# A change to a kernel

A Trainium2 kernel in raw Bass. Each change is traced through the code before it is run; then its result is given, and at the end why.

## The inputs

The reference program's inputs, by name, type and shape:

~~~text
x: float32 [64, 32, 256]
cond_2048: float32 [64, 256]
L0_cond_ada_w: float32 [256, 1536]
L0_cond_ada_b: float32 [1536]
L0_cond_qkv_w: float32 [256, 6144]
L0_cond_qkv_b: float32 [6144]
L0_cond_out_w: float32 [2048, 256]
L0_cond_out_b: float32 [256]
L0_cond_ffn_w1: float32 [256, 1024]
L0_cond_ffn_b1: float32 [1024]
L0_cond_ffn_w2: float32 [1024, 256]
L0_cond_ffn_b2: float32 [256]
L1_cond_W_ih: float32 [256, 768]
L1_cond_W_hh: float32 [256, 768]
L1_cond_b_ih: float32 [768]
L1_cond_b_hh: float32 [768]
L2_cond_rms_weight: float32 [256]
L2_cond_Wk: float32 [256, 256]
L2_cond_Wo: float32 [256, 256]
L2_cond_ln_gamma: float32 [256]
L2_cond_ln_beta: float32 [256]
L3_cond_coupling: float32 [256, 256]
L3_cond_bias: float32 [256]
~~~

## The kernel

This version passes the check below. Parts that the changes do not touch are left out, as marked.

~~~python
import numpy as np
import concourse.bass as bass
from concourse import mybir
F32 = mybir.dt.float32
F32R = mybir.dt.float32r
BF16 = mybir.dt.bfloat16
ACT = mybir.ActivationFunctionType
ALU = mybir.AluOpType
AX = mybir.AxisListType
P = 128
B, T, D = 64, 32, 256
KC = D // P
TOK = B * T
NG = 4
GT = TOK // NG
GB = B // NG
NT = GT // P
BT = P // T
HEADS, DH = 16, 128
NU = 4
HU = HEADS // NU
INNER = HEADS * DH
MLP = 4 * D
MC = MLP // P
NBLK, BLK = 8, T // 8
DT, EPSILON, ALPHA, BETA, CLAMP = 0.01, 0.08, 0.7, 0.8, 20.0
LN_EPS = 1e-6
A_P = EPSILON * DT / 2
WARM_GRU, WARM_RK = 32, 20
VEC = {}
_at = 0
for _name, _n in (("ada_b", 12), ("qkv_b", 48), ("out_b", 2), ("ffn_b1", 8), ("ffn_b2", 2), ("b_ih", 6),
                  ("b_hh", 6), ("rms_w", 2), ("ln_gamma", 2), ("ln_beta", 2), ("l3_bias", 2)):
    VEC[_name] = _at
    _at += _n
NVEC = _at
SHIFT1, SCALE1, GATE1, SHIFT2, SCALE2, GATE2 = range(6)
SOFT = ("max", "sub", "sum", "recip", "norm", "tr0", "tr1", "tr2", "tr3")
GATE = ("gate0", "add0", "gate1", "add1")
GRU_DVE = ("pre_r", "pre_z", "r_bias", "n_base", "z_h", "r_hn", "pre_n", "zc_n", "h")
GRU_ACT = ("r", "z", "zc", "n")
GRU_PE = ("r", "z", "hn")
RK_ACT = ("tanh", "square")
RK_DVE = ("Z1", "w1", "B1", "e2", "q2",
          "Z2", "w2", "B2", "e3", "q3",
          "Z3", "w3", "R", "S2", "B3", "e4", "q4",
          "Z4", "S3", "w4", "B4", "S4", "p_raw", "p", "e1", "q_raw", "q")
RK_POOL = ("Ea", "M1", "Eb", "M2", "R1", "R1t", "S1", "M3")
def at(step, events, name):
    return step * len(events) + events.index(name) + 1
def build(nc, xT, cond, ada_w, qkv_w, out_w, ffn_w1, ffn_w2, w_ih, w_hh, wk, wo, coup, vecs, out):
    from contextlib import ExitStack
    ctx = ExitStack()
    base = (nc.sbuf_base + 127) // 128 * 128
    end = nc.sbuf_usable_end
    KB = 1024
    def place(name, shape, dtype, offset):
        size = (int(np.prod(shape[1:])) * (2 if dtype == BF16 else 4) + 31) // 32 * 32
        assert offset + size <= end, (name, offset + size, end)
        return nc.alloc_sbuf_tensor_at(name, shape, dtype, offset=offset), offset + size
    def row(at_, *tiles):
        made = []
        for name, shape, dtype in tiles:
            t, at_ = place(name, shape, dtype, at_)
            made.append(t)
        return (*made, at_)
    with ctx:
        x_all, ada, vec, cnd, ones, eps_t, gb, idle, perm = row(
            base, ("x_all", [P, KC, TOK], F32), ("ada", [P, 12, B], F32), ("vec", [P, NVEC], F32),
            ("cnd", [P, KC, B], F32), ("ones", [P, P], F32),
            ("eps_t", [P, 8], F32), ("gb", [P, 8], F32), ("idle", [P, P], BF16))
# ... lines 72 to 87 left out
        assert f_w <= a_w
        (xtb, xorig, fc, fsq, frs, gel, ysc, ih_raw, hh, ih_hi, ih_lo, wk_sb, wo_sb, cp, f_end) = row(
            a_w, ("xtb", [P, KC, T, B], F32), ("xorig", [P, KC, TOK], F32), ("fc", [P, KC, GT], F32),
            ("fsq", [P, KC, GT], F32), ("frs", [P, GT], F32), ("gel", [P, 2, GT], F32), ("ysc", [P, GT], F32),
            ("ih_raw", [P, KC, 3 * D], F32), ("hh", [P, KC, 3 * D], F32),
            ("ih_hi", [P, KC, 3 * D], F32R), ("ih_lo", [P, KC, 3 * D], F32R),
            ("wk_sb", [P, KC, D], F32), ("wo_sb", [P, KC, D], F32), ("cp", [P, KC, D], F32))
        (gi, y_hi, y_lo, ht, ar, az, rg, zg, zcg, ng, rb, nb, zh, rn, pn, zn, bhn, g_end) = row(
            perm, ("gi", [P, 6, T, B], F32), ("y_hi", [P, KC, TOK], F32R), ("y_lo", [P, KC, TOK], F32R),
            ("ht", [P, KC, B], F32), *[(n, [P, KC, B], F32) for n in (
                "ar", "az", "rg", "zg", "zcg", "ng", "rb", "nb", "zh", "rn", "pn", "zn", "bhn")])
        (yt, h_all, g_all, d_all, blk, keys, keys2, wqr, s_rs, s_sc, s_at, s_mx, s_wb, att, l_end) = row(
            perm, ("yt", [P, KC, T, B], F32), ("h_all", [P, KC, T, B], F32), ("g_all", [P, KC, T, B], F32),
            ("d_all", [P, KC, T + 1, B], F32),
            ("blk", [P, KC, NBLK, B], F32), ("keys", [P, KC, NBLK * B], F32), ("keys2", [P, KC, NBLK * B], F32),
            ("wqr", [P, KC, P], F32), ("s_rs", [P, NBLK * B], F32), ("s_sc", [P, NBLK, B], F32),
            ("s_at", [P, NBLK, B], F32), ("s_mx", [P, 2, B], F32), ("s_wb", [P, NBLK, B], F32),
            ("att", [P, KC, B], F32))
        assert g_end <= a_w and l_end <= a_w
        RKN = ("q", "th", "qsq", "w", "Bk", "Z", "e_a", "e_b", "e_c", "e_d", "M", "Mt", "Ea", "Eb", "R1", "R",
               "R1t", "S1", "S2", "S3", "S4", "pr", "p", "k_a", "k_b", "third", "qraw", "q2", "q3", "q4")
        rk = {}
        off = a_w + 16 * KB
        for n in RKN:
            rk[n], off = place("rk_" + n, [P, KC, B], F32, off)
        assert off <= a_w + 32 * KB
        ps = ctx.enter_context(nc.psum_tensor("ps", [P, 8, 512], F32))
        PJ = (0, 1)
        SB = 2
        OB = (3, 4)
        YB = (5, 6)
        TB = 7
        def sem(name):
            return ctx.enter_context(nc.semaphore(name))
# ... lines 122 to 128 left out
        proj_done, act_evac, dve_evac, scores_done, soft, exp_done = (sem(n) for n in (
            "proj_done", "act_evac", "dve_evac", "scores_done", "soft", "exp_done"))
        pv_done, ohi_done, olo_done, out_done, gate_done = (sem(n) for n in (
            "pv_done", "ohi_done", "olo_done", "out_done", "gate_done"))
        l2_pe, l2_dve, l2_act, l2_pool, m_hi_s, m_lo_s, fw_hi, fw_lo = (sem(n) for n in (
            "l2_pe", "l2_dve", "l2_act", "l2_pool", "m_hi_s", "m_lo_s", "fw_hi", "fw_lo"))
        up_done, gel_done, glo_done, down_done, fgate, ffn_out = (sem(n) for n in (
            "up_done", "gel_done", "glo_done", "down_done", "fgate", "ffn_out"))
        iw_hi, iw_lo, y_split, gi_mm, gi_act = (sem(n) for n in (
            "iw_hi", "iw_lo", "y_split", "gi_mm", "gi_act"))
        h0, gru_pe, gru_act, gru_dve, gru_out = (sem(n) for n in ("h0", "gru_pe", "gru_act", "gru_dve", "gru_out"))
        p_pe, p_dve, p_act, p_pool = (sem(n) for n in ("p_pe", "p_dve", "p_act", "p_pool"))
        rk_pe, rk_act, rk_dve, rk_pool, rk_mt, rk_out, rk0, stored = (sem(n) for n in (
            "rk_pe", "rk_act", "rk_dve", "rk_pool", "rk_mt", "rk_out", "rk0", "stored"))
        def col(name, i):
            return vec[:, VEC[name] + i:VEC[name] + i + 1]
        def ada_rows(which, g, c=None):
            lo = 2 * which
            bs = bass.ds(g * GB, GB) if not isinstance(g, int) else slice(g * GB, g * GB + GB)
            if c is not None:
                return ada[:, lo + c, bs].unsqueeze(2).to_broadcast([P, GB, T])
            return ada[:, lo:lo + 2, bs].unsqueeze(3).to_broadcast([P, KC, GB, T])
        def group(tile, g, c=None):
            ts = bass.ds(g * GT, GT) if not isinstance(g, int) else slice(g * GT, g * GT + GT)
            return tile[:, :, ts] if c is None else tile[:, c, ts]
        def by_batch(ap):
            return ap.rearrange("p (b t) -> p b t", t=T)
        counts_from_one = {"pe": (pv_done, out_done, down_done, gi_mm),
                           "act": (gel_done, gi_act),
                           "dve": (olo_done, gate_done, glo_done, fgate, gru_dve, rk_dve),
                           "pool": (ffn_out, gru_out, rk_out)}
        def start_counts(engine, name):
            for s in counts_from_one[name]:
                engine.sem_inc(s, 1)
        block = ctx.enter_context(nc.Block())
        @block.sync
        def _(sp):
            sp.dma_start(vec[:, :], vecs).then_inc(ld_v, 16)
            sp.dma_start(cnd[:, :, :], cond).then_inc(ld_v, 16)
            sp.dma_start(x_all[:, :, 0:GT], xT[:, :, 0:GT]).then_inc(ld_x0, 16)
            sp.dma_start(ada_sb[:, :, :], ada_w).then_inc(ld_ada, 16)
            sp.dma_start(BD[:, 0:12, :].rearrange("p a b -> p (a b)"), qkv_w[0, :, 0, :]).then_inc(ld_w[0], 16)
            sp.dma_start(stage[:, :, :].rearrange("p a b -> p (a b)"), qkv_w[0, :, 1, :]).then_inc(ld_w[1], 16)
            sp.dma_start(x_all[:, :, GT:TOK], xT[:, :, GT:TOK]).then_inc(ld_x, 16)
            n = 0
            for u in range(1, NU + 1):
                for kc in range(KC if u < NU else 0):
                    if n == 0:
                        sp.wait_ge(w_rdy, 2)
                    else:
                        sp.wait_ge(pool_w, 2 * n)
                    sp.dma_start(stage[:, :, :].rearrange("p a b -> p (a b)"),
                                 qkv_w[u, :, kc, :]).then_inc(ld_stage, 16)
                    n += 1
                sp.wait_ge(pool_w, 2 * n)
                sp.dma_start(stage[:, 0:2, :].rearrange("p a b -> p (a b)"),
                             out_w[:, HU * (u - 1) * D:HU * u * D]).then_inc(ld_stage, 16)
                n += 1
            sp.wait_ge(proj_done, 12 * NU * NG)
            sp.dma_start(f1_raw[:, :, :], ffn_w1).then_inc(ld_ffn, 16)
            sp.dma_start(f2_raw[:, :, :], ffn_w2).then_inc(ld_ffn, 16)
            sp.wait_ge(gate_done, 1 + len(GATE) * NG)
            sp.wait_ge(out_done, 1 + HEADS * NG)
            sp.dma_start(xorig[:, :, :], xT).then_inc(ld_late, 16)
            sp.dma_start(ih_raw[:, :, :], w_ih).then_inc(ld_late, 16)
            sp.dma_start(hh[:, :, :], w_hh).then_inc(ld_late, 16)
            sp.dma_start(wk_sb[:, :, :], wk).then_inc(ld_late, 16)
            sp.dma_start(wo_sb[:, :, :], wo).then_inc(ld_late, 16)
            sp.dma_start(cp[:, :, :], coup).then_inc(ld_late, 16)
            for i in range(4):
                sp.wait_ge(rk_out, 1 + 8 * (i + 1))
                sp.dma_start(out[:, :, 8 * i:8 * i + 8, :], xtb[:, :, 8 * i:8 * i + 8, :]).then_inc(stored, 16)
            sp.wait_ge(stored, 64)
        @block.tensor
        def _(pe):
            start_counts(pe, "pe")
            def three(out_, pairs, first=True, last=True):
                n = 3 * len(pairs)
                i = 0
                for lh, ll, rh, rl in pairs:
                    for lhsT, rhs in ((lh, rh), (ll, rh), (lh, rl)):
                        r = pe.matmul(out_, lhsT, rhs, start=first and i == 0, stop=last and i == n - 1)
                        i += 1
                return r
            def stat(src, s):
                for c in range(KC):
                    r = pe.matmul(ps[:, TB, :], ones[:, :], src[c], start=c == 0, stop=c == KC - 1)
                r.then_inc(s, 1)
            def ln_mean(g):
                if not isinstance(g, int) or g:
                    pe.wait_ge(ln_act, 2 * g)
                    pe.wait_ge(ld_x, 16)
                else:
                    pe.wait_ge(ld_x0, 16)
                stat([group(x_all, g, c) for c in range(KC)], ln_pe)
            def ln_var(g):
                pe.wait_ge(ln_act, 2 * g + 1)
                stat([sq[:, c, :] for c in range(KC)], ln_pe)
            def proj(n, ng, u, piece):
# ... lines 228 to 235 left out
                if p >= 2 or not (isinstance(n, int) and n == 0):
                    pe.wait_ge(act_evac if p % 2 == 0 else dve_evac, 6 * n + p // 2)
                o = ps[:, PJ[p % 2], :]
                if kind == "v":
# ... lines 240 to 247 left out
            def scores(n, h):
                pe.wait_ge(act_evac, 6 * n + h + 1)
                pe.wait_ge(dve_evac, 6 * n + h + 1)
                if h == 0 and not (isinstance(n, int) and n == 0):
                    pe.wait_ge(soft, len(SOFT) * (n - 1) + 2)
                for i in range(NT):
                    for j in range(BT):
                        t = slice(i * P + j * T, i * P + j * T + T)
                        r = pe.matmul(ps[j * T:j * T + T, SB, (i * HU + h) * T:(i * HU + h) * T + T],
                                      qk[:, 0, h % 2, t], qk[:, 1, h % 2, t], start=True, stop=True)
                r.then_inc(scores_done, 1)
            def pv(U, h):
                if h == 0:
                    pe.wait_ge(soft, len(SOFT) * (U + 1))
                    pe.wait_ge(act_evac, 6 * (U + 1))
                    pe.wait_ge(dve_evac, 6 * (U + 1))
                pe.wait_ge(olo_done, 1 + 4 * U + max(h - 1, 0))
                for i in range(NT):
                    r = pe.matmul(ps[:, OB[h % 2], i * P:i * P + P], V[:, i, h * DH:h * DH + DH],
                                  BD[:, i * HU + h, :], start=True, stop=True)
                r.then_inc(pv_done, 1)
            def head_sum(U, u, h, g):
                pe.wait_ge(olo_done, 1 + 4 * U + h + 1)
                if h == 0:
                    pe.wait_ge(pool_w, 6 * (u + 1) if u < 3 else 20)
                    if u == 0:
                        pe.wait_ge(gate_done, 1 + len(GATE) * g)
                k = HU * u + h
                for c in range(KC):
                    cs = slice(c * P, c * P + P)
                    r = three(ps[:, YB[c], :], [(wo_hi[:, k, cs], wo_lo[:, k, cs], o_hi[:, h % 2, :], o_lo[:, h % 2, :])],
                              first=k == 0, last=k == HEADS - 1)
                r.then_inc(out_done, 1)
# ... lines 281 to 290 left out
            FIRST = [("q", 0), ("k", 0), ("q", 1), ("k", 1), ("S", 0), ("q", 2), ("k", 2), ("S", 1), ("q", 3), ("k", 3),
                     ("S", 2), ("v", 0), ("S", 3), ("v", 1), ("v", 2), ("v", 3)]
            STEP = [("q", 0), ("k", 0), ("q", 1), ("k", 1), ("S", 0), ("q", 2), ("k", 2), ("S", 1), ("PV", 0), ("q", 3),
# ... lines 294 to 311 left out
            def attention(g, last):
                for u in range(NU):
                    U = NU * g + u
                    if not last and u == 0:
                        ln_mean(g + 1)
                    if not last and u == 1:
                        ln_var(g + 1)
                    run(STEP, U, u, g, not (last and u == NU - 1))
# ... lines 320 to 322 left out
            def l2_mean(g):
                if not isinstance(g, int) or g:
                    pe.wait_ge(l2_act, 2 * g)
                else:
                    pe.wait_ge(gate_done, 1 + len(GATE) * NG)
                    pe.wait_ge(ln_act, 2 * NG)
                stat([group(x_all, g, c) for c in range(KC)], l2_pe)
            def l2_var(g):
                pe.wait_ge(l2_act, 2 * g + 1)
                stat([fsq[:, c, :] for c in range(KC)], l2_pe)
# ... lines 333 to 358 left out
            def keep_warm(n):
                for _ in range(n):
                    pe.matmul(ps[:, TB, 0:P], idle[:, :], idle[:, :], start=True, stop=True)
            def input_gates(j, m):
                if m == 0:
                    pe.wait_ge(y_split, 2 * j + 2)
                pe.wait_ge(gi_act, 1 + 6 * j + max(m - 1, 0))
                ms = slice(m * P, m * P + P)
                js = slice(0, GT) if isinstance(j, int) and j == 0 else bass.ds(GT * j, GT)
                three(ps[:, PJ[m % 2], :], [(ih_hi[:, c, ms], ih_lo[:, c, ms], y_hi[:, c, js], y_lo[:, c, js])
                                            for c in range(KC)]).then_inc(gi_mm, 1)
# ... lines 370 to 417 left out
            with pe.Fori(0, T) as t:
                for k in range(4):
                    pe.wait_ge(rk_act, 8 * t + 2 * k + 1)
                    for c in range(KC):
                        for kk in range(KC):
                            r = pe.matmul(ps[:, SB if k % 2 == 0 else OB[0], c * B:c * B + B], cp[:, kk, c * P:c * P + P],
                                          rk["th"][:, kk, :], start=kk == 0, stop=kk == KC - 1)
                    r.then_inc(rk_pe, 1)
                    keep_warm(WARM_RK)
        @block.scalar
        def _(act):
            start_counts(act, "act")
            def ln_square(g):
                act.wait_ge(ln_dve, 2 * g + 1)
                if not isinstance(g, int) or g:
                    act.wait_ge(ln_pe, 2 * g)
                act.activation(sq[:, :, :], xc[:, :, :], ACT.Square).then_inc(ln_act, 1)
            def ln_sqrt(g):
                act.wait_ge(ln_pe, 2 * g + 2)
                if not isinstance(g, int) or g:
                    act.wait_ge(ln_pool, 3 * g)
                act.activation(rs[:, :], ps[:, TB, :], ACT.Sqrt, bias=eps_t[:, 0:1]).then_inc(ln_act, 1)
            def high(g):
                act.wait_ge(ln_pool, 3 * g + 3)
                if not isinstance(g, int) or g:
                    act.wait_ge(proj_done, 48 * g)
                act.activation(x_hi[:, :, :], xc[:, :, :], ACT.Copy).then_inc(x1_hi, 1)
            def query(n, u, h):
                act.wait_ge(proj_done, 12 * n + 2 * h + 1)
                if h >= 2 or not (isinstance(n, int) and n == 0):
                    act.wait_ge(scores_done, 4 * n + h - 1)
                else:
                    act.wait_ge(ada_mm, 1)
                act.activation(qk[:, 0, h % 2, :], ps[:, PJ[0], :], ACT.Identity,
                               bias=col("qkv_b", HU * u + h)).then_inc(act_evac, 1)
            def value(n, i):
                act.wait_ge(proj_done, 12 * n + 8 + i + 1)
                if not (isinstance(n, int) and n == 0):
                    act.wait_ge(pv_done, 1 + 4 * n)
                act.activation(V[:, i, :], ps[:, PJ[0], :], ACT.Copy).then_inc(act_evac, 1)
            def exp(U):
                act.wait_ge(soft, len(SOFT) * U + 2)
                act.activation(Pr[:, :, :], Pr[:, :, :], ACT.Exp, scale=DH ** -0.5).then_inc(exp_done, 1)
            def out_high(U, u, h):
                act.wait_ge(pv_done, 1 + 4 * U + h + 1)
                act.wait_ge(out_done, 1 + 4 * U + max(h - 1, 0))
                act.activation(o_hi[:, h % 2, :], ps[:, OB[h % 2], :], ACT.Identity,
                               bias=col("qkv_b", 2 * HEADS + HU * u + h)).then_inc(ohi_done, 1)
# ... lines 466 to 477 left out
            def attention(g, last):
                for u in range(NU):
                    U = NU * g + u
# ... lines 481 to 506 left out
            def l2_square(g):
                act.wait_ge(l2_dve, 2 * g + 1)
                if not isinstance(g, int) or g:
                    act.wait_ge(l2_pe, 2 * g)
                act.activation(fsq[:, :, :], fc[:, :, :], ACT.Square).then_inc(l2_act, 1)
            def l2_sqrt(g):
                act.wait_ge(l2_pe, 2 * g + 2)
                if not isinstance(g, int) or g:
                    act.wait_ge(l2_pool, 3 * g)
                act.activation(frs[:, :], ps[:, TB, :], ACT.Sqrt, bias=eps_t[:, 0:1]).then_inc(l2_act, 1)
            def m_high(g):
                act.wait_ge(l2_pool, 3 * g + 3)
                if not isinstance(g, int) or g:
                    act.wait_ge(up_done, MC * g)
                act.activation(m_hi[:, :, :], fc[:, :, :], ACT.Copy).then_inc(m_hi_s, 1)
            def ffn(g, last):
                for m in range(MC):
                    act.wait_ge(up_done, MC * g + m + 1)
                    act.wait_ge(glo_done, 1 + MC * g + max(m - 1, 0))
                    act.activation(gel[:, m % 2, :], ps[:, PJ[m % 2], :], ACT.Gelu,
                                   bias=col("ffn_b1", m)).then_inc(gel_done, 1)
# ... lines 528 to 548 left out
            def gates_out(j, m):
                act.wait_ge(gi_mm, 1 + 6 * j + m + 1)
                ts = slice(0, 8) if isinstance(j, int) and j == 0 else bass.ds(8 * j, 8)
                act.activation(gi[:, m, ts, :].rearrange("p t b -> p (t b)"), ps[:, PJ[m % 2], :],
                               ACT.Identity, bias=gb[:, m:m + 1]).then_inc(gi_act, 1)
            for m in range(6):
                gates_out(0, m)
            def recur(t, j, s_, last):
                def wait_dve(name):
                    act.wait_ge(gru_dve, 1 + at(t, GRU_DVE, name))
                wait_dve("pre_r")
                act.activation(rg[:, :, :], ar[:, :, :], ACT.Sigmoid).then_inc(gru_act, 1)
                wait_dve("pre_z")
                act.activation(zg[:, :, :], az[:, :, :], ACT.Sigmoid).then_inc(gru_act, 1)
                act.activation(zcg[:, :, :], az[:, :, :], ACT.Sigmoid, scale=-1.0).then_inc(gru_act, 1)
                wait_dve("pre_n")
                act.activation(ng[:, :, :], pn[:, :, :], ACT.Tanh).then_inc(gru_act, 1)
                if not last and s_ >= 2:
                    gates_out(j + 1, s_ - 2)
# ... lines 568 to 580 left out
                act.wait_ge(p_dve, 19 + 3 * j)
                if j:
                    act.wait_ge(p_pe, 4 + 2 * j)
                act.activation(fsq[:, :, :], fc[:, :, :], ACT.Square).then_inc(p_act, 1)
                act.wait_ge(p_pe, 6 + 2 * j)
                act.activation(frs[:, :], ps[:, TB, :], ACT.Sqrt, bias=eps_t[:, 0:1]).then_inc(p_act, 1)
            act.activation(gb[:, 7:8], gb[:, 0:1], ACT.Tanh)
            act.wait_ge(rk0, 2)
            with act.Fori(0, T) as t:
                for k in range(4):
                    qk_ = rk[("q", "q2", "q3", "q4")[k]]
                    if k:
                        act.wait_ge(rk_dve, 1 + at(t, RK_DVE, ("q2", "q3", "q4")[k - 1]))
                    else:
                        act.wait_ge(rk_dve, 1 + len(RK_DVE) * t)
                    act.activation(rk["th"][:, :, :], qk_[:, :, :], ACT.Tanh).then_inc(rk_act, 1)
                    act.activation(rk["qsq"][:, :, :], qk_[:, :, :], ACT.Square).then_inc(rk_act, 1)
        @block.vector
        def _(dve):
            start_counts(dve, "dve")
            dve.memset(idle[:, :], 0.0)
            dve.memset(ones[:, :], 1.0 / D)
            dve.memset(eps_t[:, :], LN_EPS).then_inc(consts, 1)
            def ln_center(g):
                dve.wait_ge(ln_pe, 2 * g + 1)
                if not isinstance(g, int) or g:
                    dve.wait_ge(x1_lo, g)
                dve.tensor_tensor(xc[:, :, :], group(x_all, g),
                                  ps[:, TB, :].unsqueeze(1).to_broadcast([P, KC, GT]), ALU.subtract).then_inc(ln_dve, 1)
            def ln_recip(g):
                dve.wait_ge(ln_act, 2 * g + 2)
                dve.reciprocal(rs[:, :], rs[:, :]).then_inc(ln_dve, 1)
            def low(g):
                dve.wait_ge(x1_hi, g + 1)
                dve.tensor_tensor(x_lo[:, :, :], xc[:, :, :], x_hi[:, :, :].bitcast(F32), ALU.subtract).then_inc(x1_lo, 1)
            def key(n, u, h):
                dve.wait_ge(proj_done, 12 * n + 2 * h + 2)
                if h >= 2 or not (isinstance(n, int) and n == 0):
                    dve.wait_ge(scores_done, 4 * n + h - 1)
                dve.tensor_scalar(qk[:, 1, h % 2, :], ps[:, PJ[1], :], col("qkv_b", HEADS + HU * u + h), None,
                                  ALU.add).then_inc(dve_evac, 1)
            def value(n, i):
                dve.wait_ge(proj_done, 12 * n + 8 + i + 1)
                if not (isinstance(n, int) and n == 0):
                    dve.wait_ge(pv_done, 1 + 4 * n)
                dve.tensor_copy(V[:, i, :], ps[:, PJ[1], :]).then_inc(dve_evac, 1)
            def out_low(U, u, h):
                dve.wait_ge(ohi_done, 4 * U + h + 1)
                dve.scalar_tensor_tensor(o_lo[:, h % 2, :], ps[:, OB[h % 2], :], col("qkv_b", 2 * HEADS + HU * u + h),
                                         o_hi[:, h % 2, :].bitcast(F32), ALU.add, ALU.subtract).then_inc(olo_done, 1)
            def soft_wait(U, name):
                dve.wait_ge(soft, at(U, SOFT, name))
            S = ps[:, SB, :].rearrange("p (a s) -> p a s", s=T)
            whole = [P, NT * HU, T]
            def soft_a(U):
                dve.wait_ge(scores_done, 4 * U + 4)
                dve.reduce_max(mx[:, :], S, axis=AX.X).then_inc(soft, 1)
                soft_wait(U, "max")
                dve.tensor_tensor(Pr[:, :, :], S, mx[:, :].unsqueeze(2).to_broadcast(whole), ALU.subtract).then_inc(soft, 1)
            def soft_b(U):
                dve.wait_ge(exp_done, U + 1)
                dve.reduce_sum(sm[:, :], Pr[:, :, :], axis=AX.X).then_inc(soft, 1)
                soft_wait(U, "sum")
                dve.reciprocal(sm[:, :], sm[:, :]).then_inc(soft, 1)
                soft_wait(U, "recip")
                dve.tensor_tensor(Pr[:, :, :], Pr[:, :, :], sm[:, :].unsqueeze(2).to_broadcast(whole), ALU.mult).then_inc(soft, 1)
            def soft_c(U):
                soft_wait(U, "norm")
                dve.wait_ge(pv_done, 1 + 4 * U)
                for j in range(BT):
                    js = slice(j * T, j * T + T)
                    dve.transpose(BD[js, :, js], Pr[js, :, :]).then_inc(soft, 1)
            def gate(g):
                scratch = Pr[:, :, :].rearrange("p a s -> p (a s)")
                dve.wait_ge(out_done, 1 + 16 * g + 16)
                for c in range(KC):
                    if c:
                        dve.wait_ge(gate_done, 1 + at(g, GATE, "add0"))
                    dve.scalar_tensor_tensor(by_batch(scratch), by_batch(ps[:, YB[c], :]), col("out_b", c),
                                             ada_rows(GATE1, g, c), ALU.add, ALU.mult).then_inc(gate_done, 1)
                    dve.wait_ge(gate_done, 1 + at(g, GATE, f"gate{c}"))
                    dve.tensor_tensor(group(x_all, g, c), group(x_all, g, c), scratch, ALU.add).then_inc(gate_done, 1)
            ln_center(0)
            dve.wait_ge(ld_v, 32)
# ... lines 665 to 671 left out
            for kc, src in enumerate((BD[:, 0:12, :].rearrange("p a b -> p (a b)"),
                                      stage[:, :, :].rearrange("p a b -> p (a b)"))):
                dve.wait_ge(w_hi0, kc + 1)
                dve.tensor_tensor(W_lo[:, 0, kc, :, :].rearrange("p a b -> p (a b)"), src,
                                  W_hi[:, 0, kc, :, :].rearrange("p a b -> p (a b)").bitcast(F32),
                                  ALU.subtract).then_inc(w_rdy, 1)
            dve.wait_ge(w_rdy, 1)
            dve.memset(BD[:, :, :], 0.0).then_inc(ada_dn, 1)
# ... lines 680 to 685 left out
            def attention(g, last):
                for u in range(NU):
                    U = NU * g + u
# ... lines 689 to 719 left out
            def l2_center(g):
                dve.wait_ge(l2_pe, 2 * g + 1)
                if not isinstance(g, int) or g:
                    dve.wait_ge(m_lo_s, g)
                dve.tensor_tensor(fc[:, :, :], group(x_all, g),
                                  ps[:, TB, :].unsqueeze(1).to_broadcast([P, KC, GT]), ALU.subtract).then_inc(l2_dve, 1)
            def l2_recip(g):
                dve.wait_ge(l2_act, 2 * g + 2)
                dve.reciprocal(frs[:, :], frs[:, :]).then_inc(l2_dve, 1)
            def m_low(g):
                dve.wait_ge(m_hi_s, g + 1)
                dve.tensor_tensor(m_lo[:, :, :], fc[:, :, :], m_hi[:, :, :].bitcast(F32), ALU.subtract).then_inc(m_lo_s, 1)
            def ffn(g, last):
                for m in range(MC):
                    dve.wait_ge(gel_done, 1 + 2 * (MC * g + m) + 2)
                    dve.tensor_tensor(g_lo[:, m, :], gel[:, m % 2, :], g_hi[:, m, :].bitcast(F32),
                                      ALU.subtract).then_inc(glo_done, 1)
                    if m == 1 and not last:
                        l2_center(g + 1)
# ... lines 739 to 742 left out
                for c in range(KC):
                    dve.wait_ge(down_done, 1 + KC * g + c + 1)
                    dve.wait_ge(ffn_out, 1 + 4 * g + 2 * c)
                    dve.scalar_tensor_tensor(by_batch(ysc[:, :]), by_batch(ps[:, YB[c], :]), col("ffn_b2", c),
                                             ada_rows(GATE2, g, c), ALU.add, ALU.mult).then_inc(fgate, 1)
            l2_center(0)
            l2_recip(0)
            dve.wait_ge(fw_hi, 1)
            dve.tensor_tensor(f1_lo[:, :, :], f1_raw[:, :, :], f1_hi[:, :, :].bitcast(F32), ALU.subtract).then_inc(fw_lo, 1)
            dve.wait_ge(fw_hi, 2)
            dve.tensor_tensor(f2_lo[:, :, :], f2_raw[:, :, :], f2_hi[:, :, :].bitcast(F32), ALU.subtract).then_inc(fw_lo, 1)
            m_low(0)
            with dve.Fori(0, NG - 1) as g:
                ffn(g, False)
            ffn(NG - 1, True)
            dve.wait_ge(iw_hi, 1)
            dve.tensor_tensor(ih_lo[:, :, :], ih_raw[:, :, :], ih_hi[:, :, :].bitcast(F32), ALU.subtract).then_inc(iw_lo, 1)
            dve.wait_ge(down_done, 1 + KC * NG)
            dve.wait_ge(glo_done, 1 + MC * NG)
# ... lines 762 to 766 left out
            def recur(t):
                def half(bank):
                    return ps[:, bank, 0:KC * B].rearrange("p (c b) -> p c b", b=B)
                def gates(part):
                    return gi[:, KC * part:KC * part + KC, bass.ds(t, 1), :].rearrange("p c t b -> p c (t b)")
                def mine(name):
                    dve.wait_ge(gru_dve, 1 + at(t, GRU_DVE, name))
                dve.wait_ge(gru_pe, at(t, GRU_PE, "r"))
                dve.tensor_tensor(ar[:, :, :], half(SB), gates(0), ALU.add).then_inc(gru_dve, 1)
                dve.wait_ge(gru_pe, at(t, GRU_PE, "z"))
                dve.tensor_tensor(az[:, :, :], half(OB[0]), gates(1), ALU.add).then_inc(gru_dve, 1)
                dve.wait_ge(gru_act, at(t, GRU_ACT, "r"))
                dve.tensor_tensor(rb[:, :, :], rg[:, :, :], bhn[:, :, :], ALU.mult).then_inc(gru_dve, 1)
                mine("r_bias")
                dve.tensor_tensor(nb[:, :, :], rb[:, :, :], gates(2), ALU.add).then_inc(gru_dve, 1)
                dve.wait_ge(gru_act, at(t, GRU_ACT, "z"))
                dve.tensor_tensor(zh[:, :, :], zg[:, :, :], ht[:, :, :], ALU.mult).then_inc(gru_dve, 1)
                dve.wait_ge(gru_pe, at(t, GRU_PE, "hn"))
                dve.tensor_tensor(rn[:, :, :], half(OB[1]), rg[:, :, :], ALU.mult).then_inc(gru_dve, 1)
                mine("r_hn")
                dve.tensor_tensor(pn[:, :, :], rn[:, :, :], nb[:, :, :], ALU.add).then_inc(gru_dve, 1)
                dve.wait_ge(gru_act, at(t, GRU_ACT, "n"))
                dve.tensor_tensor(zn[:, :, :], ng[:, :, :], zcg[:, :, :], ALU.mult).then_inc(gru_dve, 1)
                dve.wait_ge(gru_out, 1 + t)
                mine("zc_n")
                dve.tensor_tensor(ht[:, :, :], zn[:, :, :], zh[:, :, :], ALU.add).then_inc(gru_dve, 1)
            with dve.Fori(0, T // 8) as j:
                dve.wait_ge(gi_act, 1 + 6 * (j + 1))
                for s_ in range(8):
                    recur(8 * j + s_)
            dve.wait_ge(gru_out, 1 + T)
            dve.wait_ge(gru_dve, 1 + len(GRU_DVE) * T)
            seq = [0]
            def step(r):
                seq[0] += 1
                r.then_inc(p_dve, 1)
            def done():
                dve.wait_ge(p_dve, seq[0])
# ... lines 805 to 847 left out
                dve.wait_ge(p_act, 5 + 2 * j)
                step(dve.reciprocal(frs[:, :], frs[:, :]))
                done()
                step(dve.tensor_tensor(yj, fc[:, :, :], frs[:, :].unsqueeze(1).to_broadcast([P, KC, GT]), ALU.mult))
            dve.tensor_copy(rk["q"][:, :, :], cnd[:, :, :])
            dve.wait_ge(p_pool, 20)
            dve.tensor_tensor(rk["e_a"][:, :, :], d_all[:, :, 0, :], cnd[:, :, :], ALU.subtract).then_inc(rk0, 2)
            dve.wait_ge(rk0, 2)
            r_ = {n: rk[n][:, :, :] for n in rk}
            STT = dve.scalar_tensor_tensor
            with dve.Fori(0, T) as t:
                def mine(name):
                    dve.wait_ge(rk_dve, 1 + at(t, RK_DVE, name))
                def pool(name):
                    dve.wait_ge(rk_pool, at(t, RK_POOL, name))
                def sq_done(k):
                    dve.wait_ge(rk_act, 8 * t + 2 * k + 2)
                def a_of(k):
                    return ps[:, SB if k % 2 == 0 else OB[0], 0:KC * B].rearrange("p (c b) -> p c b", b=B)
                def inc(r):
                    r.then_inc(rk_dve, 1)
                M, Ad = ALU.mult, ALU.add
                names = ("q", "q2", "q3", "q4")
                es = ("e_a", "e_b", "e_c", "e_d")
                coef = (DT / 2, DT / 2, DT)
                for k in range(3):
                    ck, pk = coef[k], coef[k] * EPSILON
                    if k:
                        mine(f"e{k + 1}")
                    else:
                        dve.wait_ge(rk_dve, 1 + len(RK_DVE) * t)
                    inc(STT(r_["Z"], r_[es[k]], ck, r_["q"], M, Ad))
                    sq_done(k)
                    inc(STT(r_["w"], r_["qsq"], -3.0, r_[names[k]], Ad, M))
                    if k == 2:
                        pool("R1t")
                        inc(STT(r_["R"], r_["q3"], 2 / 3, r_["R1t"], M, Ad))
                        pool("S1")
                        inc(STT(r_["S2"], r_["e_c"], -2.0, r_["S1"], M, Ad))
                    mine(f"w{k + 1}")
                    inc(STT(r_["Bk"], r_["w"], -ck / 3, r_["Z"], M, Ad))
                    pool(f"M{k + 1}")
                    inc(STT(r_[es[k + 1]], r_[names[k]], -pk, r_["M"], M, Ad))
                    dve.wait_ge(rk_pe, 4 * t + k + 1)
                    mine(f"B{k + 1}")
                    inc(STT(r_[names[k + 1]], a_of(k), ck, r_["Bk"], M, Ad))
                c4 = DT / 6
                mine("e4")
                inc(STT(r_["Z"], r_["e_d"], c4, r_["R"], M, Ad))
                inc(STT(r_["S3"], r_["e_d"], -(1 - A_P * BETA), r_["S2"], M, Ad))
                sq_done(3)
                inc(STT(r_["w"], r_["qsq"], -3.0 - 1 / c4, r_["q4"], Ad, M))
                mine("w4")
                inc(STT(r_["Bk"], r_["w"], -c4 / 3, r_["Z"], M, Ad))
                mine("S3")
                inc(STT(r_["S4"], r_["q4"], A_P, r_["S3"], M, Ad))
                mine("S4")
                inc(STT(r_["pr"], r_["S4"], 1 / 3, h_all[:, :, bass.ds(t, 1), :].rearrange("p c t b -> p c (t b)"), M, Ad))
                mine("p_raw")
                inc(dve.tensor_scalar(r_["p"], r_["pr"], CLAMP, -CLAMP, ALU.min, ALU.max))
                mine("p")
                pool("M3")
                inc(dve.tensor_tensor(r_["e_a"], d_all[:, :, bass.ds(t + 1, 1), :].rearrange("p c t b -> p c (t b)"),
                                      r_["p"], ALU.subtract))
                dve.wait_ge(rk_pe, 4 * t + 4)
                mine("B4")
                inc(STT(r_["qraw"], a_of(3), c4, r_["Bk"], M, Ad))
                mine("q_raw")
                dve.wait_ge(rk_out, 1 + t)
                inc(dve.tensor_scalar(r_["q"], r_["qraw"], CLAMP, -CLAMP, ALU.min, ALU.max))
        @block.gpsimd
        def _(pool):
            start_counts(pool, "pool")
            TT, TS = pool.tensor_tensor, pool.tensor_scalar
            def modulate(buf, factors, which_scale, which_shift, g, s_dve, s_pool):
                pool.wait_ge(s_dve, 2 * g + 2)
                TT(buf[:, :, :], buf[:, :, :], factors[:, :].unsqueeze(1).to_broadcast([P, KC, GT]), ALU.mult).then_inc(s_pool, 1)
                pool.wait_ge(s_pool, 3 * g + 1)
                b4 = buf[:, :, :].rearrange("p c (b t) -> p c b t", t=T)
                for i, (which, op) in enumerate(((which_scale, ALU.mult), (which_shift, ALU.add))):
                    for c in range(KC):
                        r = TT(b4[:, c], b4[:, c], ada_rows(which, g, c), op)
                    r.then_inc(s_pool, 1)
                    if i == 0:
                        pool.wait_ge(s_pool, 3 * g + 2)
# ... lines 933 to 935 left out
            def split(hi, lo, src):
                nonlocal n
                pool.wait_ge(ld_stage, 16 * (n + 1))
                TS(hi, src, 1.0, 0.0, ALU.mult, ALU.add).then_inc(pool_w, 1)
                pool.wait_ge(pool_w, 2 * n + 1)
                TT(lo, src, hi.bitcast(F32), ALU.subtract).then_inc(pool_w, 1)
                n += 1
            flat = stage[:, :, :].rearrange("p a b -> p (a b)")
# ... lines 944 to 952 left out
            def finish(g):
                for c in range(KC):
                    pool.wait_ge(fgate, 1 + KC * g + c + 1)
                    TT(ysc[:, :], ysc[:, :], group(x_all, g, c), ALU.add).then_inc(ffn_out, 1)
                    if c == 0:
                        pool.wait_ge(ld_late, 96)
                    pool.wait_ge(ffn_out, 1 + 4 * g + 2 * c + 1)
                    dst = xtb[:, c, :, bass.ds(g * GB, GB)] if not isinstance(g, int) else xtb[:, c, :, g * GB:g * GB + GB]
                    TT(dst.rearrange("p t b -> p b t"), by_batch(ysc[:, :]), by_batch(group(xorig, g, c)),
                       ALU.add).then_inc(ffn_out, 1)
            modulate(fc, frs, SCALE2, SHIFT2, 0, l2_dve, l2_pool)
            with pool.Fori(0, NG - 1) as g:
# ... lines 965 to 967 left out
            def split_inputs(j):
                t8, at8 = (slice(0, 8), slice(0, GT)) if isinstance(j, int) else (bass.ds(8 * j, 8), bass.ds(GT * j, GT))
                for c in range(KC):
                    r = pool.tensor_copy(y_hi[:, c, at8], xtb[:, c, t8, :].rearrange("p t b -> p (t b)"))
                r.then_inc(y_split, 1)
                pool.wait_ge(y_split, 2 * j + 1)
                TT(y_lo[:, :, at8], xtb[:, :, t8, :].rearrange("p c t b -> p c (t b)"), y_hi[:, :, at8].bitcast(F32),
                   ALU.subtract).then_inc(y_split, 1)
            def keep_state(t):
                pool.wait_ge(gru_dve, 1 + len(GRU_DVE) * t + len(GRU_DVE))
                xt = xtb[:, :, bass.ds(t, 1), :].rearrange("p c t b -> p c (t b)") if not isinstance(t, int) else xtb[:, :, t, :]
                TT(xt, xt, ht[:, :, :], ALU.add).then_inc(gru_out, 1)
            pool.wait_ge(ffn_out, 1 + 4 * NG)
            pool.wait_ge(down_done, 1 + KC * NG)
            split_inputs(0)
            with pool.Fori(0, NG - 1) as j:
                for s_ in range(8):
                    keep_state(8 * j + s_)
                    if s_ == 0:
                        split_inputs(j + 1)
            for s_ in range(8):
                keep_state(8 * (NG - 1) + s_)
            pool.wait_ge(gru_out, 1 + T)
            pool.memset(d_all[:, :, T, :], 0.0)
            for name, value in (("k_a", -A_P * BETA), ("k_b", -2 * A_P * BETA), ("third", 1 / 3)):
                pool.memset(rk[name][:, :, :], value)
            for j in range(4):
                js = slice(8 * j, 8 * j + 8)
                pool.wait_ge(p_dve, 21 + 3 * j)
                def flatc(tile, c):
                    return tile[:, c, js, :].rearrange("p t b -> p (t b)")
                for c in range(KC):
                    r = TS(flatc(yt, c), flatc(yt, c), col("ln_gamma", c), col("ln_beta", c), ALU.mult, ALU.add)
                r.then_inc(p_pool, 1)
                pool.wait_ge(p_pool, 5 * j + 1)
                TT(xtb[:, :, js, :].rearrange("p c t b -> p c (t b)"), xtb[:, :, js, :].rearrange("p c t b -> p c (t b)"),
                   yt[:, :, js, :].rearrange("p c t b -> p c (t b)"), ALU.add).then_inc(p_pool, 1)
                pool.wait_ge(p_pool, 5 * j + 2)
                for c in range(KC):
                    r = TS(flatc(d_all, c), flatc(xtb, c), 1.0, col("l3_bias", c), ALU.mult, ALU.add)
                r.then_inc(p_pool, 1)
                pool.wait_ge(p_pool, 5 * j + 3)
                for c in range(KC):
                    TS(flatc(g_all, c), flatc(d_all, c), A_P * BETA, -A_P * ALPHA, ALU.mult, ALU.add)
                    r = TS(flatc(h_all, c), flatc(d_all, c), 1 - A_P * BETA / 3, A_P * ALPHA / 3, ALU.mult, ALU.add)
                r.then_inc(p_pool, 2)
            pool.wait_ge(rk0, 2)
            pool.wait_ge(p_pool, 20)
            r_ = {n: rk[n][:, :, :] for n in rk}
            with pool.Fori(0, T) as t:
                gt = g_all[:, :, bass.ds(t, 1), :].rearrange("p c t b -> p c (t b)")
                def dve_(name):
                    pool.wait_ge(rk_dve, 1 + at(t, RK_DVE, name))
                def mine(name):
                    pool.wait_ge(rk_pool, at(t, RK_POOL, name))
                def linear(k, e, E):
                    TT(r_["Mt"], r_[e], r_["k_a" if E == "Ea" else "k_b"], ALU.mult).then_inc(rk_mt, 1)
                    pool.wait_ge(rk_mt, 3 * t + k + 1)
                    TT(r_["M"], r_["Mt"], r_[E], ALU.add).then_inc(rk_pool, 1)
                pool.wait_ge(rk_dve, 1 + len(RK_DVE) * t)
                TT(r_["Ea"], r_["e_a"], gt, ALU.add).then_inc(rk_pool, 1)
                mine("Ea")
                linear(0, "e_a", "Ea")
                TT(r_["Eb"], r_["Ea"], gt, ALU.add).then_inc(rk_pool, 1)
                dve_("e2")
                linear(1, "e_b", "Ea")
                dve_("q2")
                TT(r_["R1"], r_["q2"], r_["q"], ALU.subtract).then_inc(rk_pool, 1)
                mine("R1")
                TT(r_["R1t"], r_["R1"], r_["third"], ALU.mult).then_inc(rk_pool, 1)
                TT(r_["S1"], r_["e_a"], r_["e_b"], ALU.subtract).then_inc(rk_pool, 1)
                dve_("e3")
                mine("Eb")
                linear(2, "e_c", "Eb")
                xt = xtb[:, :, bass.ds(t, 1), :].rearrange("p c t b -> p c (t b)")
                pool.wait_ge(rk_dve, 1 + len(RK_DVE) * t + len(RK_DVE))
                TT(xt, xt, r_["q"], ALU.add).then_inc(rk_out, 1)
def _features(a):
    a = np.asarray(a)
    return np.moveaxis(a.reshape(-1, P, *a.shape[1:]), 0, 1)
def kernel(**inputs):
    import concourse.bacc as bacc
    from concourse.bass_utils import run_bass_kernel_spmd
    a = {k: np.asarray(v) for k, v in inputs.items()}
    qkv = a["L0_cond_qkv_w"].reshape(KC, P, 3, NU, HU * DH)
    arrays = {
        "xT": _features(a["x"].reshape(TOK, D).T),
        "cond": _features(a["cond_2048"].T),
# ... lines 1056 to 1071 left out
    args = [nc.dram_tensor(k, v.shape, mybir.dt.from_np(v.dtype), kind="ExternalInput").ap() for k, v in arrays.items()]
    out = nc.dram_tensor("out", (P, KC, T, B), F32, kind="ExternalOutput").ap()
# ... lines 1074 to 1078 left out
~~~

## The check

Each version is built for the chip and then run in the instruction-level simulator with its race detector on. The run must end, and the outputs must be finite and agree with the reference within bounds. A version can fail by a data race, a semaphore race, a deadlock, NaN or inf, wrong values, a read of memory that it has not written, or a refusal by the build. The simulator fills memory that was never written with NaN and refuses most reads of bytes that still belong to an earlier tile.

## Change 1, to the kernel above

~~~diff
--- before.py
+++ after.py
@@ -41,11 +41,12 @@
 GRU_ACT = ("r", "z", "zc", "n")
 GRU_PE = ("r", "z", "hn")
 RK_ACT = ("tanh", "square")
-RK_DVE = ("Z1", "w1", "B1", "e2", "q2",
-          "Z2", "w2", "B2", "e3", "q3",
-          "Z3", "w3", "R", "S2", "B3", "e4", "q4",
-          "Z4", "S3", "w4", "B4", "S4", "p_raw", "p", "e1", "q_raw", "q")
-RK_POOL = ("Ea", "M1", "Eb", "M2", "R1", "R1t", "S1", "M3")
+RK_DVE = ("Z1", "w1", "B1", "M1", "e2", "q2",
+          "Z2", "w2", "B2", "M2", "e3", "q3",
+          "Z3", "w3", "R", "S2", "B3", "M3", "e4", "q4",
+          "Z4", "S3", "w4", "B4", "S4", "p_raw", "q_raw", "q", "p", "e1")
+RK_POOL = ("Ea", "Eb", "rows", "R1", "R1t", "S1")
+RK_START = 3
 def at(step, events, name):
     return step * len(events) + events.index(name) + 1
 def build(nc, xT, cond, ada_w, qkv_w, out_w, ffn_w1, ffn_w2, w_ih, w_hh, wk, wo, coup, vecs, out):
@@ -97,15 +98,15 @@
             ("ht", [P, KC, B], F32), *[(n, [P, KC, B], F32) for n in (
                 "ar", "az", "rg", "zg", "zcg", "ng", "rb", "nb", "zh", "rn", "pn", "zn", "bhn")])
         (yt, h_all, g_all, d_all, blk, keys, keys2, wqr, s_rs, s_sc, s_at, s_mx, s_wb, att, l_end) = row(
-            perm, ("yt", [P, KC, T, B], F32), ("h_all", [P, KC, T, B], F32), ("g_all", [P, KC, T, B], F32),
+            perm, ("yt", [P, KC, T, B], F32), ("h_all", [P, KC, T, B], F32), ("g_all", [P, KC, T + 1, B], F32),
             ("d_all", [P, KC, T + 1, B], F32),
             ("blk", [P, KC, NBLK, B], F32), ("keys", [P, KC, NBLK * B], F32), ("keys2", [P, KC, NBLK * B], F32),
             ("wqr", [P, KC, P], F32), ("s_rs", [P, NBLK * B], F32), ("s_sc", [P, NBLK, B], F32),
             ("s_at", [P, NBLK, B], F32), ("s_mx", [P, 2, B], F32), ("s_wb", [P, NBLK, B], F32),
             ("att", [P, KC, B], F32))
         assert g_end <= a_w and l_end <= a_w
-        RKN = ("q", "th", "qsq", "w", "Bk", "Z", "e_a", "e_b", "e_c", "e_d", "M", "Mt", "Ea", "Eb", "R1", "R",
-               "R1t", "S1", "S2", "S3", "S4", "pr", "p", "k_a", "k_b", "third", "qraw", "q2", "q3", "q4")
+        RKN = ("q", "th", "qsq", "w", "Bk", "Z", "e_a", "e_b", "e_c", "e_d", "M", "Ea", "Eb", "R1", "R",
+               "R1t", "S1", "S2", "S3", "S4", "pr", "p", "third", "g_row", "h_row", "d_row", "qraw", "q2", "q3", "q4")
         rk = {}
         off = a_w + 16 * KB
         for n in RKN:
@@ -138,8 +139,8 @@
             "iw_hi", "iw_lo", "y_split", "gi_mm", "gi_act"))
         h0, gru_pe, gru_act, gru_dve, gru_out = (sem(n) for n in ("h0", "gru_pe", "gru_act", "gru_dve", "gru_out"))
         p_pe, p_dve, p_act, p_pool = (sem(n) for n in ("p_pe", "p_dve", "p_act", "p_pool"))
-        rk_pe, rk_act, rk_dve, rk_pool, rk_mt, rk_out, rk0, stored = (sem(n) for n in (
-            "rk_pe", "rk_act", "rk_dve", "rk_pool", "rk_mt", "rk_out", "rk0", "stored"))
+        rk_pe, rk_act, rk_dve, rk_pool, rk_out, rk0, stored = (sem(n) for n in (
+            "rk_pe", "rk_act", "rk_dve", "rk_pool", "rk_out", "rk0", "stored"))
         def col(name, i):
             return vec[:, VEC[name] + i:VEC[name] + i + 1]
         def ada_rows(which, g, c=None):
@@ -159,7 +160,7 @@
                            "pool": (ffn_out, gru_out, rk_out)}
         def start_counts(engine, name):
             for s in counts_from_one[name]:
-                engine.sem_inc(s, 1)
+                engine.sem_inc(s, RK_START if s is rk_dve else 1)
         block = ctx.enter_context(nc.Block())
         @block.sync
         def _(sp):
@@ -590,9 +591,9 @@
                 for k in range(4):
                     qk_ = rk[("q", "q2", "q3", "q4")[k]]
                     if k:
-                        act.wait_ge(rk_dve, 1 + at(t, RK_DVE, ("q2", "q3", "q4")[k - 1]))
+                        act.wait_ge(rk_dve, RK_START + at(t, RK_DVE, ("q2", "q3", "q4")[k - 1]))
                     else:
-                        act.wait_ge(rk_dve, 1 + len(RK_DVE) * t)
+                        act.wait_ge(rk_dve, RK_START + len(RK_DVE) * t - 2)
                     act.activation(rk["th"][:, :, :], qk_[:, :, :], ACT.Tanh).then_inc(rk_act, 1)
                     act.activation(rk["qsq"][:, :, :], qk_[:, :, :], ACT.Square).then_inc(rk_act, 1)
         @block.vector
@@ -857,7 +858,7 @@
             STT = dve.scalar_tensor_tensor
             with dve.Fori(0, T) as t:
                 def mine(name):
-                    dve.wait_ge(rk_dve, 1 + at(t, RK_DVE, name))
+                    dve.wait_ge(rk_dve, RK_START + at(t, RK_DVE, name))
                 def pool(name):
                     dve.wait_ge(rk_pool, at(t, RK_POOL, name))
                 def sq_done(k):
@@ -875,7 +876,7 @@
                     if k:
                         mine(f"e{k + 1}")
                     else:
-                        dve.wait_ge(rk_dve, 1 + len(RK_DVE) * t)
+                        dve.wait_ge(rk_dve, RK_START + len(RK_DVE) * t)
                     inc(STT(r_["Z"], r_[es[k]], ck, r_["q"], M, Ad))
                     sq_done(k)
                     inc(STT(r_["w"], r_["qsq"], -3.0, r_[names[k]], Ad, M))
@@ -886,7 +887,9 @@
                         inc(STT(r_["S2"], r_["e_c"], -2.0, r_["S1"], M, Ad))
                     mine(f"w{k + 1}")
                     inc(STT(r_["Bk"], r_["w"], -ck / 3, r_["Z"], M, Ad))
-                    pool(f"M{k + 1}")
+                    pool("Ea" if k < 2 else "Eb")
+                    inc(STT(r_["M"], r_[es[k]], -pk * BETA, r_["Ea" if k < 2 else "Eb"], M, Ad))
+                    mine(f"M{k + 1}")
                     inc(STT(r_[es[k + 1]], r_[names[k]], -pk, r_["M"], M, Ad))
                     dve.wait_ge(rk_pe, 4 * t + k + 1)
                     mine(f"B{k + 1}")
@@ -902,19 +905,20 @@
                 mine("S3")
                 inc(STT(r_["S4"], r_["q4"], A_P, r_["S3"], M, Ad))
                 mine("S4")
-                inc(STT(r_["pr"], r_["S4"], 1 / 3, h_all[:, :, bass.ds(t, 1), :].rearrange("p c t b -> p c (t b)"), M, Ad))
-                mine("p_raw")
-                inc(dve.tensor_scalar(r_["p"], r_["pr"], CLAMP, -CLAMP, ALU.min, ALU.max))
-                mine("p")
-                pool("M3")
-                inc(dve.tensor_tensor(r_["e_a"], d_all[:, :, bass.ds(t + 1, 1), :].rearrange("p c t b -> p c (t b)"),
-                                      r_["p"], ALU.subtract))
+                pool("rows")
+                inc(STT(r_["pr"], r_["S4"], 1 / 3, r_["h_row"], M, Ad))
                 dve.wait_ge(rk_pe, 4 * t + 4)
                 mine("B4")
                 inc(STT(r_["qraw"], a_of(3), c4, r_["Bk"], M, Ad))
                 mine("q_raw")
                 dve.wait_ge(rk_out, 1 + t)
+                pool("R1")
                 inc(dve.tensor_scalar(r_["q"], r_["qraw"], CLAMP, -CLAMP, ALU.min, ALU.max))
+                mine("p_raw")
+                inc(dve.tensor_scalar(r_["p"], r_["pr"], CLAMP, -CLAMP, ALU.min, ALU.max))
+                mine("p")
+                pool("S1")
+                inc(dve.tensor_tensor(r_["e_a"], r_["d_row"], r_["p"], ALU.subtract))
         @block.gpsimd
         def _(pool):
             start_counts(pool, "pool")
@@ -989,8 +993,8 @@
                 keep_state(8 * (NG - 1) + s_)
             pool.wait_ge(gru_out, 1 + T)
             pool.memset(d_all[:, :, T, :], 0.0)
-            for name, value in (("k_a", -A_P * BETA), ("k_b", -2 * A_P * BETA), ("third", 1 / 3)):
-                pool.memset(rk[name][:, :, :], value)
+            pool.memset(g_all[:, :, T, :], 0.0)
+            pool.memset(rk["third"][:, :, :], 1 / 3)
             for j in range(4):
                 js = slice(8 * j, 8 * j + 8)
                 pool.wait_ge(p_dve, 21 + 3 * j)
@@ -1014,33 +1018,28 @@
             pool.wait_ge(rk0, 2)
             pool.wait_ge(p_pool, 20)
             r_ = {n: rk[n][:, :, :] for n in rk}
+            pool.tensor_copy(r_["g_row"], g_all[:, :, 0, :])
             with pool.Fori(0, T) as t:
-                gt = g_all[:, :, bass.ds(t, 1), :].rearrange("p c t b -> p c (t b)")
+                def at_step(tile, i):
+                    return tile[:, :, bass.ds(i, 1), :].rearrange("p c t b -> p c (t b)")
                 def dve_(name):
-                    pool.wait_ge(rk_dve, 1 + at(t, RK_DVE, name))
+                    pool.wait_ge(rk_dve, RK_START + at(t, RK_DVE, name))
                 def mine(name):
                     pool.wait_ge(rk_pool, at(t, RK_POOL, name))
-                def linear(k, e, E):
-                    TT(r_["Mt"], r_[e], r_["k_a" if E == "Ea" else "k_b"], ALU.mult).then_inc(rk_mt, 1)
-                    pool.wait_ge(rk_mt, 3 * t + k + 1)
-                    TT(r_["M"], r_["Mt"], r_[E], ALU.add).then_inc(rk_pool, 1)
-                pool.wait_ge(rk_dve, 1 + len(RK_DVE) * t)
-                TT(r_["Ea"], r_["e_a"], gt, ALU.add).then_inc(rk_pool, 1)
+                pool.wait_ge(rk_dve, RK_START + len(RK_DVE) * t)
+                TT(r_["Ea"], r_["e_a"], r_["g_row"], ALU.add).then_inc(rk_pool, 1)
                 mine("Ea")
-                linear(0, "e_a", "Ea")
-                TT(r_["Eb"], r_["Ea"], gt, ALU.add).then_inc(rk_pool, 1)
-                dve_("e2")
-                linear(1, "e_b", "Ea")
+                TT(r_["Eb"], r_["Ea"], r_["g_row"], ALU.add).then_inc(rk_pool, 1)
+                pool.tensor_copy(r_["h_row"], at_step(h_all, t))
+                pool.tensor_copy(r_["d_row"], at_step(d_all, t + 1))
+                pool.tensor_copy(r_["g_row"], at_step(g_all, t + 1)).then_inc(rk_pool, 1)
                 dve_("q2")
                 TT(r_["R1"], r_["q2"], r_["q"], ALU.subtract).then_inc(rk_pool, 1)
                 mine("R1")
                 TT(r_["R1t"], r_["R1"], r_["third"], ALU.mult).then_inc(rk_pool, 1)
                 TT(r_["S1"], r_["e_a"], r_["e_b"], ALU.subtract).then_inc(rk_pool, 1)
-                dve_("e3")
-                mine("Eb")
-                linear(2, "e_c", "Eb")
                 xt = xtb[:, :, bass.ds(t, 1), :].rearrange("p c t b -> p c (t b)")
-                pool.wait_ge(rk_dve, 1 + len(RK_DVE) * t + len(RK_DVE))
+                dve_("q")
                 TT(xt, xt, r_["q"], ALU.add).then_inc(rk_out, 1)
 def _features(a):
     a = np.asarray(a)
~~~

### Trace

1. The diff, hunk by hunk.
 - `RK_DVE` gains M1, M2, M3 and moves q_raw, q ahead of p, e1. `RK_POOL` becomes Ea, Eb, rows, R1, R1t, S1. `RK_START = 3` is new.
 - `g_all` grows to T + 1 rows. `rk` drops Mt, k_a, k_b and adds g_row, h_row, d_row.
 - Semaphore `rk_mt` goes. `start_counts` adds 3 to `rk_dve`.
 - ScalarE's waits on `rk_dve` are rebased, and the k = 0 wait is lowered by 2.
 - VectorE computes M itself, reads h_row and d_row, and clamps q before p.
 - GpSimd clears row T of `g_all`, copies g_row before the loop, copies three rows in each trip, and loses `linear`.

2. Counts. `RK_DVE` has 6 + 6 + 8 + 10 = 30 names. VectorE issues, for k = 0, Z, w, Bk, M, e_b, q2. For k = 2 it issues Z, w, R, S2, Bk, M, e_d, q4. The tail is Z, S3, w, Bk, S4, pr, qraw, q, p, e_a. Names and order agree. `RK_POOL` has 6 names, issued as Ea, Eb, the third copy (rows), R1, R1t, S1, which also agree.

3. Is ScalarE's lowered wait right? "q" is event 28. For t = 1 the wait is 3 + 30 - 2 = 31, and q of t = 0 gives 3 + 28 = 31. For t = 16 both are 481, for t = 31 both are 931. At t = 0 the wait is 1, met by the start count, and `act.wait_ge(rk0, 2)` covers the initial q. The early start overwrites th and qsq: PE's last read of th is behind `dve.wait_ge(rk_pe, 4 * t + 4)` before q_raw, and w4 reads qsq before B4, which is waited on. Bank SB is rewritten by PE after q, while its last reader, q4, finished earlier. This closes.

4. Are the M formulas equal? `A_P = EPSILON * DT / 2`. For k = 0 and 1, pk = DT/2 * EPSILON = A_P, so -pk * BETA equals the old k_a. For k = 2, pk is twice that, matching k_b. The tensors are e_a with Ea, e_b with Ea, e_c with Eb, as before. VectorE waits `pool("Ea")` or `pool("Eb")`, and `mine("M1")` stands before e2 reads M. M is overwritten at k = 1 only after `mine("e2")`. All operands are F32 in SBUF starting at partition 0. Closed.

5. Waits removed with `pool("M3")`. q is overwritten by the clamp while GpSimd's R1 reads q: `pool("R1")` guards it, value 4 at t = 0, 190 at t = 31. The output add of the previous trip reads q: `dve.wait_ge(rk_out, 1 + t)`. e_a is overwritten while Ea and S1 read it: `pool("S1")` covers both. e_b of the next trip is also behind that wait. Ea and Eb are rewritten at t + 1 after e1, later than M1 to M3. Closed.

6. h_row and d_row. At trip t GpSimd writes them, then rows reaches 6t + 3; VectorE reads h_row after `pool("rows")` and d_row after `pool("S1")`. They are rewritten at t + 1 only after `RK_START + 30(t+1)`, that is after e1. At t = 31 the reads use row 32 of `g_all` and `d_all`; both are cleared. Closed.

7. Space. The new perm row sums to 16384 * 2 + 16896 * 2 + 4096 * 3 + 1024 + 2048 * 3 + 512 + 2048 + 512 = 89088 bytes. The GRU row sums to 49152 + 32768 + 14 * 512 = 89088, already within `a_w`, so `l_end <= a_w` holds. `rk` has 29 tiles of 512 bytes, 14848, inside 16 KB. The new memset of row 32 falls on old gi and y_hi bytes. Their readers are finished by `pool.wait_ge(gru_out, 1 + T)`, since the last h depends on all input gates.

8. Deadlock? In trip 0, Ea waits for 3, supplied at the start. VectorE's M1 waits for Ea, R1 waits for q2, the q clamp waits for R1, p and e_a follow, and `dve_("q")` releases the output add. No cycle appears.

9. g_row before the loop. The lines are `pool.tensor_copy(r_["g_row"], g_all[:, :, 0, :])` with no increment, then `pool.wait_ge(rk_dve, RK_START + len(RK_DVE) * t)`, then `TT(r_["Ea"], r_["e_a"], r_["g_row"], ALU.add)`. Does anything order the copy's write before this read? At t = 0 the wait needs 3, which `start_counts` supplied at the start of the kernel. `rk0` and `p_pool` are waited on before the copy, so neither covers it. The copy carries no semaphore at all, and VectorE's first event after it does not depend on it.

10. Does the queue itself order the pair? The Trainium skill's GPSIMD Engine Reference says an instruction's completion gates what waits on its semaphore and does not hold back the next Pool instruction. The stale read it measured is across cores, whereas this pair uses the same partitions, so silicon exposure here is not established by it. Still, no completion edge exists. This code places its own waits on such pairs: `mine("Ea")` before Eb, `mine("R1")` before R1t, `pool.wait_ge(y_split, 2 * j + 1)` before y_lo. The pair of step 9 is a read after write with none of these.

11. g_row inside the loop. Eb reads g_row, and the third copy overwrites it with row t + 1. Between them stand only two copies without waits, and `mine("Ea")` lies before Eb. So at t = 0, 16 and 31 a write follows a read on the same queue with no wait. The code elsewhere guards this direction as well: `dve.wait_ge(w_rdy, 1)` before `dve.memset(BD...)`, and the add0 wait before scratch is rewritten. The read of g_row at t + 1 is safe, because e1 waited for S1, which follows rows. The unordered pairs are therefore the initial copy with Ea, and Eb with each later copy.

12. Weighing. Numbers, counts, space and cross-engine handoffs all hold. What remains is g_row: written before the loop without an increment and read by the first Ea under a wait already met, plus the unwaited overwrite after Eb. Both are present on every schedule, and the first is the earlier. The forecast is a data race report on g_row; the doubt is whether the detector treats GpSimd's same-partition accesses as ordered.

Verdict before the run: it fails with a data race (chance of passing: 15 in 100).

### Result

The version failed with a data race.

~~~text
RaceCondition: Single-core race (core 0)
READ(rk_g_row_154) without proper synchronization with prior op WRITE(rk_g_row_154) which is Pool instruction #165, but this READ is only synchronized with Pool instructions through #164.
Prior Instruction I-6163 :  PL TensorCopy wait:S[p_pool]>=20 out=[dt.float32@rk_g_row_154_set:[[128, 128], [1, 128]]] in=[dt.float32@g_all_119_set:[[4224, 128], [2112, 2], [1, 64]]] 
Current Instruction I-6174 :  PL TensorTensor wait:S[rk_dve]>=R[Pool_tmp_6171] out=[dt.float32@rk_Ea_142_set:[[128, 128], [1, 128]]] in=[dt.float32@rk_e_a_137_set:[[128, 128], [1, 128]], dt.float32@rk_g_row_154_set:[[128, 128], [1, 128]]] op=AluOpType.add  update:S[rk_pool]++1
~~~

## Trying a fix

Steps 9 and 10 found it: I-6163, the initial copy, is the unsignalled WRITE and Pool instruction #165; I-6174, the first Ea, is the READ, synchronized only through #164. Its `rk_dve` wait supplies no edge. Step 11's overwrite after Eb needs a wait too.

~~~diff
--- before.py
+++ after.py
@@ -1019,5 +1019,6 @@
             pool.wait_ge(p_pool, 20)
             r_ = {n: rk[n][:, :, :] for n in rk}
-            pool.tensor_copy(r_["g_row"], g_all[:, :, 0, :])
+            pool.tensor_copy(r_["g_row"], g_all[:, :, 0, :]).then_inc(p_pool, 1)
+            pool.wait_ge(p_pool, 21)
             with pool.Fori(0, T) as t:
                 def at_step(tile, i):
@@ -1033,4 +1034,5 @@
                 pool.tensor_copy(r_["h_row"], at_step(h_all, t))
                 pool.tensor_copy(r_["d_row"], at_step(d_all, t + 1))
+                mine("Eb")
                 pool.tensor_copy(r_["g_row"], at_step(g_all, t + 1)).then_inc(rk_pool, 1)
                 dve_("q2")
~~~

The copy raises `p_pool` from 20 to 21 and GpSimd waits for it before Ea. That increment follows a wait for 20, so VectorE's wait for 20 stays safe. `mine("Eb")` waits for 6t + 2, already issued, so no cycle forms and no `rk_pool` count moves. Later trips reach Ea through S1 and e1. The remaining risk is a second fault hidden by the early stop, in the reordered tail or the shifted tiles. Chance of passing: 87 in 100.

The patched version passed the check.

The pass confirms that the patched pair closes the reported race and that no second fault shows in the simulator; the patched version was not run on a chip. The patch cures the fault with a real completion edge and keeps the whole change. `mine("Eb")` follows from step 11, but no run tested that hunk alone. It gives up the overlap between Eb and the g_row copy, and GpSimd now stops for the first copy. No other printed place needs mending.

## Why change 1 failed

The rule that decides comes from the message: a GpSimd read of what an earlier GpSimd instruction wrote needs a wait or an explicit drain that covers the write's completion. Before the change, Ea read row 0 straight from `g_all`, whose writes `pool.wait_ge(p_pool, 20)` covered.

For a chip the matter is unclear: the stale read that the Trainium skill's GPSIMD Engine Reference measured crosses cores, while here both operands start at partition 0, so each core reads what it wrote itself.

The trace in hindsight. The verdict before the run was right, and step 9 decided it. Step 7 has a false count: "`rk` has 29 tiles of 512 bytes, 14848". The new `RKN` has 30 names, as before, so 15360 bytes, still within the 16384 available. The result settles step 12's doubt for this read after write: the detector does not take same-partition accesses on GpSimd as ordered. Step 11's overwrite after Eb was not run as a separate fault; the patched version closes it with `mine("Eb")`.

To carry over. When a change adds a Pool copy before a loop that feeds a Pool read inside it, check that the copy, or a Pool compute instruction after it, increments a semaphore, and that a wait ahead of the first read cannot be met without that increment, or that an explicit drain stands between copy and read.
